# A change to a kernel

A Trainium2 kernel in Tile for eight cores. Each change is traced through the code before it is run; then its result is given, and at the end why.

## The inputs

From the reference program:

~~~python
kernel_name = 'mk_hybrid_d1_jaxref_r8_21788d'
~~~

The reference program's inputs, by name, type and shape, before any split over the cores:

~~~text
L0_attn_a_x: bfloat16 [2, 1024, 256]
L0_attn_a_wq: bfloat16 [256, 256]
L0_attn_a_wk: bfloat16 [256, 64]
L0_attn_a_wv: bfloat16 [256, 64]
L0_attn_a_wo: bfloat16 [256, 256]
L0_attn_b_Wq: bfloat16 [256, 256]
L0_attn_b_bq: bfloat16 [256]
L0_attn_b_Wk: bfloat16 [256, 256]
L0_attn_b_bk: bfloat16 [256]
L0_attn_b_Wv: bfloat16 [256, 256]
L0_attn_b_bv: bfloat16 [256]
L0_attn_b_Wo: bfloat16 [256, 256]
L0_attn_b_bo: bfloat16 [256]
L0_ffn_w_gate_up: bfloat16 [2048, 256]
L0_ffn_w_down: bfloat16 [256, 1024]
~~~

## The kernel

This version passes the check below.

~~~python
from itertools import chain
import ml_dtypes
import numpy as np
import concourse.bass as bass
import concourse.tile as tile
from concourse import mybir
BF = mybir.dt.bfloat16
F32 = mybir.dt.float32
F16 = mybir.dt.float16
ACTF = mybir.ActivationFunctionType
ALU = mybir.AluOpType
AX = mybir.AxisListType
NEG = -1.0e30
PARTS = ((0, 192), (192, 256))
NSUB = (2, 1)
BANKS = (((0, 3, 5), (1, 2, 4)), (tuple(range(8)),))
def pieces(part, bank):
    lo, hi = PARTS[part]
    out, off = [], 0
    for j in BANKS[part][bank]:
        q0 = max(lo, 32 * j)
        out.append((j, off, q0 - lo, hi - q0))
        off += hi - q0
    return out, off
def _f16(a):
    return np.ascontiguousarray(a).astype(np.float16)
def _tables():
    freq = 10000.0 ** (-(np.arange(4) * (2.0 / 8)))
    row = np.arange(128) % 32
    d, quad = row // 4, row % 4
    sign = np.where(d % 2 == 0, -1.0, 1.0)
    def tab(pos, is_b):
        ph = pos[None, :] * freq[d // 2][:, None]
        return np.where(is_b[:, None], sign[:, None] * np.sin(ph), np.cos(ph))
    tk = tab(np.arange(1024).astype(np.float64), quad % 2 == 1)
    percore = np.zeros((4, 128, 256))
    mask = np.zeros((4, 128, 288))
    kap = np.arange(128)
    tau = np.arange(128) % 32
    kb = 4 * (kap % 32) + kap // 32
    for i in range(4):
        percore[i] = tab(4.0 * np.arange(256) + i, quad >= 2)
        mask[i, :, 0:128] = np.where(kap[None] <= 4 * tau[:, None] + i, 0, NEG)
        mask[i, :, 128:256] = np.where(kb[None] <= 4 * tau[:, None] + i, 0, NEG)
        mask[i, :, 256:288] = tau[:, None] == np.arange(32)[None]
    return _f16(tk), _f16(percore), mask.astype(ml_dtypes.bfloat16)
def drive(main, side):
    for _ in main:
        next(side, None)
def drain(gen):
    for _ in gen:
        pass
def input_shard_spec():
    return {"L0_attn_a_x": ("core_a", None, None)}
def kernel(tc, ins, outs):
    _Kernel(tc, ins, outs).run()
class _Kernel:
    def __init__(self, tc, ins, outs):
        self.tc, self.nc, self.ins, self.out = tc, tc.nc, ins, outs[0]
    def run(self):
        tc, nc = self.tc, self.nc
        with (
            tc.sbuf_pool(name="const", bufs=1) as cp,
            tc.sbuf_pool(name="work", bufs=2) as wp,
            tc.psum_pool(name="ps", bufs=1) as pp,
            tc.tile_pool(name="dram", bufs=1, space=bass.MemoryType.DRAM) as dp,
            nc.allow_non_contiguous_dma(reason="small bias loads"),
        ):
            self.cp, self.wp, self.pp, self.dp = cp, wp, pp, dp
            self.loads()
            self.acc = pp.tile([128, 2, 256], F32, name="acc", tag="acc", bufs=1)
            self.nacc = 0
            self.pend = []
            self.done = 0
            with tc.manual_schedule(engines={mybir.EngineType.PE, mybir.EngineType.DVE, mybir.EngineType.Activation}):
                self.body()
    def body(self):
        side = chain(self.project_a(), self.tail_a(0), self.tail_a(1))
        next(side)
        drive(self.attention_a(0), side)
        drive(self.attention_a(1), side)
        self.flush()
        while not self.sent[0]:
            next(side)
        drain(self.project_b(0))
        side = chain(side, self.tail_b(0), self.tail_b(1))
        drive(self.attention_b(0), side)
        self.flush()
        while not self.sent[1]:
            next(side)
        drain(self.project_b(1))
        drive(self.attention_b(1), side)
        self.flush()
        drain(side)
    def loads(self):
        nc, cp, ins = self.nc, self.cp, self.ins
        tk_np, pc_np, mk_np = _tables()
        mk_d = nc.inline_tensor(mk_np, "masks")
        tk_d = nc.inline_tensor(tk_np, "rope_k")
        pc_d = nc.inline_tensor(pc_np, "percore")
        id_d = nc.inline_tensor(_f16(np.eye(128)), "ident")
        self.pid = nc.partition_id()
        self.i = i = self.pid % 4
        self.b = self.pid // 4
        x = ins["L0_attn_a_x"]
        self.x_all = cp.tile([128, 8, 256], BF, name="x_all")
        xv = x[0].rearrange("(j p) d -> p j d", p=128)
        self.w3 = cp.tile([128, 2, 384], BF, name="w3")
        self.xT = cp.tile([128, 2, 1024], BF, name="xT")
        self.tk = cp.tile([128, 1024], F16, name="tk")
        self.pc = cp.tile([128, 256], F16, name="pc")
        self.mk = cp.tile([128, 288], BF, name="mk")
        self.ident = cp.tile([128, 128], F16, name="ident")
        nc.sync.dma_start(out=self.x_all[:, 0:4], in_=xv[:, 0:4])
        for k, (n, a, b) in enumerate((("wk", 256, 320), ("wq", 0, 256), ("wv", 320, 384))):
            nc.scalar.dma_start(out=self.w3[:, :, a:b], in_=ins["L0_attn_a_" + n].rearrange("(c p) n -> p c n", p=128))
        nc.sync.dma_start(out=self.x_all[:, 4:8], in_=xv[:, 4:8])
        nc.sync.dma_start_transpose(out=self.xT[:, :, 0:768], in_=x[0, 0:768])
        nc.scalar.dma_start(out=self.ident[:], in_=id_d[:])
        nc.scalar.dma_start(out=self.tk[:], in_=tk_d[:])
        nc.sync.dma_start_transpose(out=self.xT[:, :, 768:1024], in_=x[0, 768:1024])
        nc.gpsimd.dma_start(
            out=self.pc[:], in_=pc_d[bass.ds(i, 1)].rearrange("o p f -> (o p) f")
        )
        nc.gpsimd.dma_start(
            out=self.mk[:], in_=mk_d[bass.ds(i, 1)].rearrange("o p f -> (o p) f")
        )
        self.ones = cp.tile([128, 128], BF, name="ones")
        nc.vector.memset(self.ones[:], 1.0 / 256)
        self.vauga = cp.tile([128, 8, 8, 32], BF, name="vauga")
        nc.vector.memset(self.vauga[:], 1.0)
        self.wox = cp.tile([128, 8, 256], BF, name="wox")
        nc.vector.memset(self.wox[:], 0.0)
        zero = cp.tile([128, 1024], BF, name="zero")
        nc.vector.memset(zero[:], 0.0)
        self.on = [cp.tile([128, 8, 32], F16, name=f"on{k}") for k in range(2)]
        for t in self.on:
            nc.vector.memset(t[:], 0.0)
        self.eps = cp.tile([128, 1], F32, name="eps")
        nc.vector.memset(self.eps[:], 1e-5)
        self.half = cp.tile([128, 2], F32, name="half")
        nc.vector.memset(self.half[:], -0.5)
        self.bqk = cp.tile([128, 2, 4], BF, name="bqk")
        nc.vector.memset(self.bqk[:], 0.0)
        self.identb = cp.tile([128, 128], BF, name="identb")
        nc.gpsimd.tensor_copy(self.identb[:], self.ident[:])
        self.x_own = []
        self.x2 = [None, None]
        self.hG = [None, None]
        self.sent = [False, False]
        self.KTb = cp.tile([128, 4, 1024], F16, name="KTb")
        self.QTb = cp.tile([128, 4, 256], F16, name="QTb")
        self.hB = cp.tile([128, 2, 1024], F16, name="hB")
        self.OTb = cp.tile([128, 4, 256], F16, name="OTb")
        self.vaugb = cp.tile([128, 8, 16, 32], BF, name="vaugb")
        self.rs = cp.tile([128, 8], F32, name="rsx")
        wo = ins["L0_attn_a_wo"].rearrange("(L g s d) n -> L g d s n", L=2, g=4, s=4)
        for L in range(2):
            for g in range(4):
                nc.sync.dma_start(out=self.wox[32 * g : 32 * g + 8, 4 * L : 4 * L + 4], in_=wo[L, g])
        self.wgu = cp.tile([128, 2, 2048], BF, name="wgu")
        nc.sync.dma_start_transpose(out=self.wgu[:], in_=ins["L0_ffn_w_gate_up"][:])
        self.wd = cp.tile([128, 8, 256], BF, name="wd")
        nc.sync.dma_start_transpose(out=self.wd[:], in_=ins["L0_ffn_w_down"][:])
        self.wqb, self.wkb = (cp.tile([128, 2, 512], BF, name=n) for n in ("wqb", "wkb"))
        for w, dst in (("Wq", self.wqb), ("Wk", self.wkb)):
            pad = self.dp.tile([16, 32 * 256], BF, name="pad" + w)
            nc.sync.dma_start(out=pad[:].rearrange("h (c f) -> (h c) f", c=8), in_=zero[:, 0:1024])
            nc.sync.dma_start(
                out=pad[:, 0:4096], in_=ins["L0_attn_b_" + w].rearrange("(h d) n -> h (d n)", d=16)
            )
            nc.sync.dma_start_transpose(out=dst[:], in_=pad[:].rearrange("h (d n) -> (h d) n", n=256))
        self.wvb = cp.tile([128, 2, 256], BF, name="wvb")
        nc.sync.dma_start_transpose(out=self.wvb[:], in_=ins["L0_attn_b_Wv"][:])
        pad = self.dp.tile([256, 512], BF, name="padWo")
        nc.sync.dma_start(out=pad[:].rearrange("(p c) f -> p (c f)", p=128), in_=zero[:, 0:1024])
        nc.sync.dma_start(
            out=pad[:].rearrange("n (h r) -> n h r", r=32)[:, :, 0:16],
            in_=ins["L0_attn_b_Wo"].rearrange("n (h d) -> n h d", d=16),
        )
        self.wob = cp.tile([128, 4, 256], BF, name="wob")
        nc.sync.dma_start_transpose(out=self.wob[:], in_=pad[:])
        for k, n in enumerate(("bq", "bk")):
            bv = ins["L0_attn_b_" + n].rearrange("(t g d) -> g d t", t=4, g=4)
            for g in range(4):
                nc.sync.dma_start(out=self.bqk[32 * g : 32 * g + 16, k], in_=bv[g])
        self.bvo = cp.tile([128, 2, 256], BF, name="bvo")
        nc.sync.dma_start(out=self.bvo[:, 0], in_=ins["L0_attn_b_bv"][:].partition_broadcast(128))
        nc.sync.dma_start(out=self.bvo[:, 1], in_=ins["L0_attn_b_bo"][:].partition_broadcast(128))
    def slot(self, shape, dt=F32, name="s"):
        return self.pp.tile(shape, dt, name=name, tag="s", bufs=3)
    def ln_T(self, src, part, tag, dt, dst):
        nc, wp = self.nc, self.wp
        ns = NSUB[part]
        n = (PARTS[part][1] - PARTS[part][0]) // ns
        st = wp.tile([n, ns, 6], F32, name="st" + tag, bufs=1)
        mv = wp.tile([n, ns, 2], F32, name="mv" + tag, bufs=1)
        rs = wp.tile([n, ns], F32, name="rs" + tag, bufs=1)
        h = wp.tile([n, ns, 256], dt, name="h" + tag, bufs=1)
        for k in range(ns):
            nc.vector.bn_stats(st[:, k], src[:, k])
        for k in range(ns):
            nc.vector.bn_aggr(mv[:, k], st[:, k])
        nc.gpsimd.tensor_scalar(rs[:], mv[:, :, 1], 1e-5, None, ALU.add)
        nc.gpsimd.tensor_tensor(rs[:], rs[:], self.half[0:n, 0:ns], ALU.pow)
        yield
        yield
        for k in range(ns):
            nc.vector.tensor_scalar(
                h[:, k], src[:, k], mv[:, k, 0:1], rs[:, k : k + 1], ALU.subtract, ALU.mult
            )
        yield
        ps = self.slot([128, 2, 1024], dt, "tp")
        for k in range(ns):
            for c in range(2):
                nc.tensor.transpose(
                    ps[:, c, n * k : n * k + n], h[:, k, 128 * c : 128 * c + 128], self.ident[0:n, 0:n]
                )
        yield
        nc.vector.tensor_copy(dst[:], ps[:, :, 0 : n * ns])
    def attend(self, part, T, hd, kt, qt, vaug, kv_of, ot, mask, scale):
        banks = BANKS[part]
        for t in range(T):
            half = self.nacc % 2
            self.nacc += 1
            for b in range(len(banks)):
                p = self.scores(part, t, b, kt, qt, mask, scale)
                self.pend.append((part, t, b, p, half, hd, vaug, kv_of, ot, b == len(banks) - 1))
                yield
                if len(self.pend) > 2:
                    self.pv(*self.pend.pop(0))
                yield
    def flush(self):
        while self.pend:
            self.pv(*self.pend.pop(0))
    def scores(self, part, t, b, kt, qt, mask, scale):
        nc, wp = self.nc, self.wp
        lo, hi = PARTS[part]
        pcs, W = pieces(part, b)
        ps = [self.slot([128, 2, 512]) for _ in range(2)]
        for j, off, q0, w in pcs:
            diag = 32 * j >= lo
            for g in range(4 if diag else 0):
                nc.tensor.matmul(
                    ps[g // 2][:, g % 2, off : off + 32],
                    mask[32 * g : 32 * g + 32],
                    self.mk[32 * g : 32 * g + 32, 256:288],
                    start=True,
                    stop=False,
                    skip_group_check=True,
                )
            for g in range(4):
                nc.tensor.matmul(
                    ps[g // 2][:, g % 2, off : off + w],
                    kt(g, t, j),
                    qt[32 * g : 32 * g + 32, t, lo + q0 : hi],
                    start=not diag,
                    stop=True,
                    skip_group_check=True,
                )
        out = []
        for pair in range(2):
            p = wp.tile([128, 2, W], BF, name="p", tag=f"p{part}", bufs=8)
            nc.scalar.activation(p[:], ps[pair][:, :, 0:W], ACTF.Exp, scale=scale)
            out.append(p)
        return out
    def pv(self, part, t, b, p, half, hd, vaug, kv_of, ot, last):
        nc, wp = self.nc, self.wp
        lo, hi = PARTS[part]
        nq = hi - lo
        acc = self.acc[:, half]
        jl = hi // 32 - 1
        pcs, W = pieces(part, b)
        for j, off, q0, w in pcs:
            for g in range(4):
                nc.tensor.matmul(
                    acc[32 * g : 32 * g + 32, q0:nq],
                    vaug[:, j, kv_of(g, t)],
                    p[g // 2][:, g % 2, off : off + w],
                    start=(j == 0),
                    stop=(j == jl),
                    skip_group_check=True,
                )
        if not last:
            return
        nb = nq // 32
        tr = wp.tile([128, nb, 32], F32, name="tr", tag=f"tr{part}")
        nc.vector.transpose(tr[:].rearrange("p a b -> p (a b)"), acc[:, 0:nq])
        rl = wp.tile([128, nb, 1], F32, name="rl", tag=f"rl{part}")
        nc.vector.reciprocal(rl[:], tr[:, :, hd : hd + 1])
        on = self.on[t % 2]
        nc.vector.tensor_tensor(
            on[:, 0:nb, 0:hd], tr[:, :, 0:hd], rl[:].to_broadcast([128, nb, hd]), ALU.mult
        )
        nc.vector.transpose(ot[:, t, lo:hi], on[:, 0:nb].rearrange("p a b -> p (a b)"))
        self.done += 1
    def out_proj(self, part, T, first, ot, w):
        lo, hi = PARTS[part]
        ns = NSUB[part]
        n = (hi - lo) // ns
        y = None
        for t in range(T):
            while self.done <= first + t:
                yield
            yield
            if y is None:
                y = self.pp.tile([n, ns, 256], F32, name="y", tag="y", bufs=1)
            for a in range(ns):
                self.nc.tensor.matmul(
                    y[:, a],
                    ot[:, t, lo + n * a : lo + n * a + n],
                    w[:, t],
                    start=(t == 0 and a == 0),
                    stop=(t == T - 1),
                    skip_group_check=True,
                )
        return y
    def norm_ffn(self, x, part, dst, tag):
        nc, wp, pp = self.nc, self.wp, self.pp
        ns = NSUB[part]
        nq = PARTS[part][1] - PARTS[part][0]
        n = nq // ns
        hT = wp.tile([128, 2, nq], F16, name="hT" + tag, bufs=1)
        yield from self.ln_T(x, part, tag, F16, hT)
        yield
        hm = wp.tile([128, 8, nq], BF, name="hm" + tag, bufs=1)
        nb = 512 // (2 * nq)
        y = pp.tile([n, ns, 256], F32, name="y", tag="y", bufs=1)
        def down(ms, me):
            for m in range(ms, me):
                for a in range(ns):
                    nc.tensor.matmul(
                        y[:, a],
                        hm[:, m, n * a : n * a + n],
                        self.wd[:, m],
                        start=(m == 0 and a == 0),
                        stop=(m == 7),
                        skip_group_check=True,
                    )
        def gating(ps, sl, m0, th):
            nbk = sl.stop - sl.start
            L = nb * nq
            sg = wp.tile([128, nbk, L], F32, name="sg", tag=f"sg{part}")
            nc.vector.scalar_tensor_tensor(sg[:], th[:], 1.0, ps[:, sl, 0:L], ALU.add, ALU.mult)
            ms = m0 + sl.start * nb
            nc.vector.tensor_tensor(
                hm[:, ms : ms + nbk * nb].rearrange("p (b m) q -> p b (m q)", b=nbk),
                sg[:], ps[:, sl, L : 2 * L], ALU.mult,
            )
            return ms, ms + nbk * nb
        later = []
        for m0 in range(0, 8, 2 * nb):
            ps = self.slot([128, 2, 512], F32, "gu")
            v = ps[:, :, 0 : 2 * nb * nq].rearrange("p b (k m q) -> p b k m q", k=2, m=nb)
            for b in range(2):
                for mm in range(nb):
                    m = m0 + b * nb + mm
                    for k in range(2):
                        for c in range(2):
                            nc.tensor.matmul(
                                v[:, b, k, mm],
                                self.wgu[:, c, 1024 * k + 128 * m : 1024 * k + 128 * m + 128],
                                hT[:, c],
                                start=(c == 0),
                                stop=(c == 1),
                            )
            todo = []
            for sl in [slice(0, 2)] if nb == 1 else [slice(0, 1), slice(1, 2)]:
                th = wp.tile([128, sl.stop - sl.start, nb * nq], F32, name="th", tag=f"th{part}")
                nc.scalar.activation(th[:], ps[:, sl, 0 : nb * nq], ACTF.Tanh, scale=0.5)
                todo.append((ps, sl, m0, th))
            yield
            later += [gating(*q) for q in todo]
            yield
            while len(later) > 1:
                down(*later.pop(0))
        while later:
            down(*later.pop(0))
        yield
        nc.vector.scalar_tensor_tensor(dst[:], y[:], 0.5, x[:], ALU.mult, ALU.add)
    def project_a(self):
        nc, cp, wp = self.nc, self.cp, self.wp
        x = self.ins["L0_attn_a_x"]
        cm = self.slot([128, 384])
        for c in range(2):
            nc.tensor.matmul(cm[:], self.ones[:], self.w3[:, c], start=(c == 0), stop=(c == 1))
        wck = cp.tile([128, 2, 128], F16, name="wck")
        wcq = cp.tile([128, 2, 256], F16, name="wcq")
        def stats(a, b):
            mv = wp.tile([128, b - a, 2], F32, name="mvx", tag=f"mvx{a}", bufs=1)
            st = wp.tile([128, b - a, 6], F32, name="stx", tag=f"stx{a}", bufs=1)
            for j in range(a, b):
                nc.vector.bn_stats(st[:, j - a], self.x_all[:, j])
                nc.vector.bn_aggr(mv[:, j - a], st[:, j - a])
            return mv
        rs = self.rs
        tkr = cp.tile([128, 1024], F16, name="tkr")
        pcr = cp.tile([128, 256], F16, name="pcr")
        xTo = cp.tile([128, 2, 256], BF, name="xTo")
        def rstd(a, b, mv):
            nc.scalar.activation(rs[:, a:b], mv[:, :, 1], ACTF.Sqrt, bias=self.eps[:])
            nc.vector.reciprocal(rs[:, a:b], rs[:, a:b])
            rh = wp.tile([128, 2, b - a], BF, name="rh", tag=f"rh{a}", bufs=1)
            nc.vector.tensor_copy(rh[:, 0], rs[:, a:b])
            nc.vector.tensor_tensor(rh[:, 1], rs[:, a:b], rh[:, 0], ALU.subtract)
            bc = self.slot([128, 8, 128])
            for j in range(a, b):
                for h in range(2):
                    nc.tensor.matmul(
                        bc[:, j],
                        rh[:, h, j - a : j - a + 1].to_broadcast([128, 128]),
                        self.identb[:],
                        start=(h == 0),
                        stop=(h == 1),
                    )
            bcf = bc[:].rearrange("p j f -> p (j f)")
            nc.vector.tensor_tensor(
                tkr[:, 128 * a : 128 * b], self.tk[:, 128 * a : 128 * b], bcf[:, 128 * a : 128 * b], ALU.mult
            )
            nc.vector.tensor_tensor(
                pcr[:, 32 * a : 32 * b], self.pc[:, 32 * a : 32 * b], self.owned(bcf[:, 128 * a : 128 * b]), ALU.mult
            )
        mv0 = stats(0, 6)
        nc.vector.tensor_tensor(
            wck[:], self.w3[:, :, 256:], cm[:, 256:].unsqueeze(1).to_broadcast([128, 2, 128]), ALU.subtract
        )
        nc.vector.tensor_tensor(
            wcq[:], self.w3[:, :, 0:256], cm[:, 0:256].unsqueeze(1).to_broadcast([128, 2, 256]), ALU.subtract
        )
        wkx = cp.tile([128, 2, 2, 4, 8, 4], F16, name="wkx")
        for c in range(2):
            o = wkx[:, c].rearrange("p L g d (r q) -> p (L g d) r q", r=2)
            w = wck[:, c, 0:64]
            nc.scalar.copy(o[:, :, :, 0], w.unsqueeze(2).to_broadcast([128, 64, 2]))
            oe = wkx[:, c].rearrange("p L g (e f) (r q) -> p (L g e) f r q", f=2, r=2)
            we = w.rearrange("p (e f) -> p e f", f=2)
            for f in range(2):
                nc.scalar.copy(oe[:, :, f, :, 1], we[:, :, 1 - f : 2 - f].to_broadcast([128, 32, 2]))
        wqx = cp.tile([128, 2, 2, 4, 4, 8, 4], F16, name="wqx")
        for s in range(4):
            o = wqx[:, :, :, s].rearrange("p c L g d q -> p (c L) g d q")
            w = wcq[:].rearrange("p c (L g s d) -> p (c L) g s d", L=2, g=4, s=4)[:, :, :, s]
            nc.gpsimd.tensor_copy(o[:, :, :, :, 0:2], w.unsqueeze(4).to_broadcast([128, 4, 4, 8, 2]))
            we = w.rearrange("p k g (e f) -> p k g e f", f=2)
            oe = o.rearrange("p k g (e f) q -> p k g e f q", f=2)
            for f in range(2):
                nc.gpsimd.tensor_copy(
                    oe[:, :, :, :, f, 2:4], we[:, :, :, :, 1 - f : 2 - f].to_broadcast([128, 4, 4, 4, 2])
                )
        for c in range(2):
            nc.scalar.copy(xTo[:, c, 0:192], self.owned(self.xT[:, c, 0:768]))
        rstd(0, 6, mv0)
        KT = self.KTa = cp.tile([128, 2, 1024], F16, name="KTa")
        QT = self.QTa = cp.tile([128, 8, 256], F16, name="QTa")
        self.OTa = cp.tile([128, 8, 256], F16, name="OTa")
        def keys(L):
            ps = self.slot([128, 2, 512], F32, "kps")
            for n in range(2):
                for c in range(2):
                    nc.tensor.matmul(
                        ps[:, n, 0:384],
                        wkx[:, c, L].rearrange("p g d q -> p (g d q)"),
                        self.xT[:, c, 384 * n : 384 * n + 384],
                        start=(c == 0),
                        stop=(c == 1),
                    )
            nc.vector.tensor_tensor(
                KT[:, L, 0:768].rearrange("p (n w) -> p n w", n=2),
                ps[:, :, 0:384],
                tkr[:, 0:768].rearrange("p (n w) -> p n w", n=2),
                ALU.mult,
            )
        def queries(t0, n, part):
            lo, hi = PARTS[part]
            ps = self.slot([128, n, hi - lo], F32, "qps")
            for k in range(n):
                L, s = divmod(t0 + k, 4)
                for c in range(2):
                    nc.tensor.matmul(
                        ps[:, k],
                        wqx[:, c, L, s].rearrange("p g d q -> p (g d q)"),
                        xTo[:, c, lo:hi],
                        start=(c == 0),
                        stop=(c == 1),
                    )
            nc.vector.tensor_tensor(
                QT[:, t0 : t0 + n, lo:hi],
                ps[:],
                pcr[:, lo:hi].unsqueeze(1).to_broadcast([128, n, hi - lo]),
                ALU.mult,
            )
        def values(a, b):
            vps = self.slot([128, 8, 64], F32, "vps")
            for j in range(a, b):
                for c in range(2):
                    nc.tensor.matmul(
                        vps[:, j],
                        self.xT[:, c, 128 * j : 128 * j + 128],
                        wck[:, c, 64:128],
                        start=(c == 0),
                        stop=(c == 1),
                    )
            nc.vector.tensor_tensor(
                self.vauga[:, a:b, :, 0:8],
                vps[:, a:b].rearrange("p j (k d) -> p j k d", d=8),
                rs[:, a:b].unsqueeze(2).unsqueeze(3).to_broadcast([128, b - a, 8, 8]),
                ALU.mult,
            )
        keys(0)
        queries(0, 2, 0)
        yield
        values(0, 6)
        yield
        queries(2, 2, 0)
        yield
        keys(1)
        yield
        queries(4, 2, 0)
        yield
        queries(6, 2, 0)
        mv1 = stats(6, 8)
        for part, (lo, hi) in enumerate(PARTS):
            ns = NSUB[part]
            n = (hi - lo) // ns
            t = cp.tile([n, ns, 256], BF, name=f"x_own{part}")
            xo = x.rearrange("o (t r) d -> (o r) t d", r=4)
            for a in range(ns):
                nc.gpsimd.dma_start(
                    out=t[:, a],
                    in_=xo[bass.ds(self.i, 1), lo + n * a : lo + n * a + n].rearrange("o t d -> (o t) d"),
                )
            self.x_own.append(t)
        for _ in range(8):
            yield
        for c in range(2):
            nc.gpsimd.tensor_copy(xTo[:, c, 192:256], self.owned(self.xT[:, c, 768:1024]))
        nc.vector.tensor_scalar(rs[:, 6:8], mv1[:, :, 1], 1e-5, None, ALU.add)
        nc.gpsimd.tensor_tensor(rs[:, 6:8], rs[:, 6:8], self.half[:], ALU.pow)
        nc.gpsimd.memset(self.vaugb[:], 1.0)
        rh = wp.tile([128, 2, 2], BF, name="rh", tag="rh6", bufs=1)
        nc.vector.tensor_copy(rh[:, 0], rs[:, 6:8])
        nc.vector.tensor_tensor(rh[:, 1], rs[:, 6:8], rh[:, 0], ALU.subtract)
        for _ in range(4):
            yield
        bc = self.slot([128, 2, 128])
        for j in range(2):
            for h in range(2):
                nc.tensor.matmul(
                    bc[:, j],
                    rh[:, h, j : j + 1].to_broadcast([128, 128]),
                    self.identb[:],
                    start=(h == 0),
                    stop=(h == 1),
                )
        bcf = bc[:].rearrange("p j f -> p (j f)")
        nc.vector.tensor_tensor(tkr[:, 768:], self.tk[:, 768:], bcf, ALU.mult)
        nc.vector.tensor_tensor(pcr[:, 192:], self.pc[:, 192:], self.owned(bcf), ALU.mult)
        yield
        values(6, 8)
        yield
        ps = self.slot([128, 2, 256], F32, "kps")
        for L in range(2):
            for c in range(2):
                nc.tensor.matmul(
                    ps[:, L],
                    wkx[:, c, L].rearrange("p g d q -> p (g d q)"),
                    self.xT[:, c, 768:1024],
                    start=(c == 0),
                    stop=(c == 1),
                )
        nc.vector.tensor_tensor(
            KT[:, :, 768:], ps[:], tkr[:, 768:].unsqueeze(1).to_broadcast([128, 2, 256]), ALU.mult
        )
        yield
        queries(0, 8, 1)
    def owned(self, ap):
        return ap.rearrange("p (t r) -> p t r", r=4)[:, :, bass.ds(self.i, 1)].rearrange("p t o -> p (t o)")
    def attention_a(self, part):
        KT = self.KTa
        return self.attend(
            part, 8, 8,
            lambda g, t, j: KT[32 * g : 32 * g + 32, t // 4, 128 * j : 128 * j + 128],
            self.QTa, self.vauga, lambda g, t: 4 * (t // 4) + g, self.OTa,
            self.mk[:, 0:128], 8 ** -0.5,
        )
    def tail_a(self, part):
        nc, cp, wp = self.nc, self.cp, self.wp
        lo, hi = PARTS[part]
        nq, ns = hi - lo, NSUB[part]
        n = nq // ns
        y = yield from self.out_proj(part, 8, 8 * part, self.OTa, self.wox)
        x1 = cp.tile([n, ns, 256], F32, name=f"x1_{part}")
        nc.vector.tensor_tensor(x1[:], y[:], self.x_own[part][:], ALU.add)
        x2 = self.x2[part] = cp.tile([n, ns, 256], F32, name=f"x2_{part}")
        yield from self.norm_ffn(x1, part, x2, f"f1{part}")
        hT3 = cp.tile([128, 2, nq], F16, name=f"hT3_{part}")
        yield from self.ln_T(x2, part, f"l3{part}", F16, hT3)
        hG = cp.tile([128, 8, 2 * nq], F16, name=f"hG{part}")
        self.bcast(hG, hT3[:].rearrange("p c f -> p (c f)"), f"h{part}")
        self.hG[part] = hG
        self.sent[part] = True
        QT = self.QTb
        for t2 in range(2):
            ps = self.slot([128, 2, 512], F32, "qb")
            for k in range(2):
                t = 2 * t2 + k
                for c in range(2):
                    nc.tensor.matmul(
                        ps[:, k, 0:nq],
                        self.wqb[:, c, 128 * t : 128 * t + 128],
                        hT3[:, c],
                        start=(c == 0),
                        stop=(c == 1),
                    )
            nc.vector.tensor_tensor(
                QT[:, 2 * t2 : 2 * t2 + 2, lo:hi],
                ps[:, :, 0:nq],
                self.bqk[:, 0, 2 * t2 : 2 * t2 + 2].unsqueeze(2).to_broadcast([128, 2, nq]),
                ALU.add,
            )
    def project_b(self, part):
        nc = self.nc
        lo, hi = PARTS[part]
        hG, KT, hB = self.hG[part], self.KTb, self.hB
        j0, j1 = lo // 32, hi // 32
        src = hG[:, bass.ds(self.b * 4, 4)].rearrange("p r (c j f) -> p r c j f", c=2, f=32)
        for c in range(2):
            nc.vector.tensor_copy(
                hB[:, c, 128 * j0 : 128 * j1].rearrange("p (j r f) -> p j r f", r=4, f=32),
                src[:, :, c].rearrange("p r j f -> p j r f"),
            )
        nk = 128 * (j1 - j0)
        w = min(nk, 384)
        def keys(t):
            ps = self.slot([128, 2, 512], F32, "kb")
            for m in range(nk // w):
                for c in range(2):
                    nc.tensor.matmul(
                        ps[:, m, 0:w],
                        self.wkb[:, c, 128 * t : 128 * t + 128],
                        hB[:, c, 128 * j0 + w * m : 128 * j0 + w * m + w],
                        start=(c == 0),
                        stop=(c == 1),
                    )
            o = KT[:, t, 128 * j0 : 128 * j1].rearrange("p (m w) -> p m w", w=w)
            if part == 1 and t % 2:
                nc.scalar.activation(o, ps[:, 0 : nk // w, 0:w], ACTF.Identity, bias=self.bqk[:, 1, t : t + 1])
            else:
                nc.vector.tensor_scalar(o, ps[:, 0 : nk // w, 0:w], self.bqk[:, 1, t : t + 1], None, ALU.add)
        def values(a, b):
            ps = self.slot([128, 4, 256], F32, "vb")
            for j in range(a, b):
                for c in range(2):
                    nc.tensor.matmul(
                        ps[:, j - a],
                        hB[:, c, 128 * j : 128 * j + 128],
                        self.wvb[:, c],
                        start=(c == 0),
                        stop=(c == 1),
                    )
            nc.vector.tensor_tensor(
                self.vaugb[:, a:b, :, 0:16],
                ps[:, 0 : b - a].rearrange("p k (h d) -> p k h d", d=16),
                self.bvo[:, 0].rearrange("p (h d) -> p h d", d=16).unsqueeze(1).to_broadcast([128, b - a, 16, 16]),
                ALU.add,
            )
        keys(0)
        yield
        if part == 0:
            values(0, 3)
            yield
            values(3, 6)
        else:
            values(6, 8)
        for t in range(1, 4):
            yield
            keys(t)
    def bcast(self, every, mine, stream):
        n = mine.shape[0]
        with self.tc.collective(
            replica_groups=[list(range(8))], shared_outs=[every[:]], sems=1, stream=stream
        ) as cc:
            (recv,) = cc.sems
            cc.remote_dma_broadcast_einops(every[:], mine, remote_sem=recv, repeat="R p f -> S p R f")
            cc.wait_inc(recv, 16, acquire=[every[:]])
    def attention_b(self, part):
        KT = self.KTb
        return self.attend(
            part, 4, 16,
            lambda g, t, j: KT[32 * g : 32 * g + 32, t, 128 * j : 128 * j + 128],
            self.QTb, self.vaugb, lambda g, t: 4 * t + g, self.OTb,
            self.mk[:, 128:256], 0.25,
        )
    def tail_b(self, part):
        nc, cp = self.nc, self.cp
        lo, hi = PARTS[part]
        nq, ns = hi - lo, NSUB[part]
        n = nq // ns
        y = yield from self.out_proj(part, 4, 16 + 4 * part, self.OTb, self.wob)
        x2b = cp.tile([n, ns, 256], F32, name=f"x2b{part}")
        nc.gpsimd.tensor_tensor(
            x2b[:], self.x2[part][:], self.bvo[0:n, 1].unsqueeze(1).to_broadcast([n, ns, 256]), ALU.add
        )
        x3 = cp.tile([n, ns, 256], F32, name=f"x3_{part}")
        nc.vector.tensor_tensor(x3[:], y[:], x2b[:], ALU.add)
        xo = cp.tile([n, ns, 256], BF, name=f"xo{part}")
        yield from self.norm_ffn(x3, part, xo, f"f2{part}")
        G = cp.tile([n, 8, ns * 256], BF, name=f"G{part}")
        self.bcast(G, xo[:].rearrange("p a d -> p (a d)"), f"o{part}")
        ov = self.out[:, 4 * lo : 4 * hi].rearrange("b (a p i) d -> b a p i d", a=ns, i=4)
        Gv = G[:].rearrange("p (b i) (a d) -> p b a i d", b=2, a=ns)
        for b in range(2):
            for a in range(ns):
                (nc.sync, nc.scalar)[(a + b) % 2 if ns == 1 else a].dma_start(out=ov[b, a], in_=Gv[:, b, a])
~~~

## The check

Each version is built for the chip and then run in the instruction-level simulator with its race detector on. The run must end, and the outputs must be finite and agree with the reference within bounds. A version can fail by a data race, a semaphore race, a deadlock, NaN or inf, wrong values, a read of memory that it has not written, or a refusal by the build. The simulator fills memory that was never written with NaN and refuses most reads of bytes that still belong to an earlier tile. Tile gives a tile its slot at its first write; tiles of one tag take their slots in the order in which the code first writes them, while other ready work may be reordered; a deadlock over slots is found when the kernel is built.

## Change 1, to the kernel above

~~~diff
--- before.py
+++ after.py
@@ -11,9 +11,10 @@
 ALU = mybir.AluOpType
 AX = mybir.AxisListType
 NEG = -1.0e30
-PARTS = ((0, 192), (192, 256))
+PARTS = ((0, 160), (160, 256))
 NSUB = (2, 1)
-BANKS = (((0, 3, 5), (1, 2, 4)), (tuple(range(8)),))
+SPLIT = PARTS[0][1] // 32
+BANKS = ((tuple(range(5)),), ((0, 1, 2, 7), (3, 4, 5, 6)))
 def pieces(part, bank):
     lo, hi = PARTS[part]
     out, off = [], 0
@@ -44,9 +45,10 @@
         mask[i, :, 128:256] = np.where(kb[None] <= 4 * tau[:, None] + i, 0, NEG)
         mask[i, :, 256:288] = tau[:, None] == np.arange(32)[None]
     return _f16(tk), _f16(percore), mask.astype(ml_dtypes.bfloat16)
-def drive(main, side):
+def drive(main, *sides):
     for _ in main:
-        next(side, None)
+        for side in sides:
+            next(side, None)
 def drain(gen):
     for _ in gen:
         pass
@@ -72,26 +74,32 @@
             self.nacc = 0
             self.pend = []
             self.done = 0
-            with tc.manual_schedule(engines={mybir.EngineType.PE, mybir.EngineType.DVE, mybir.EngineType.Activation}):
+            self.ybusy = False
+            with tc.manual_schedule(engines={mybir.EngineType.PE, mybir.EngineType.DVE, mybir.EngineType.Activation, mybir.EngineType.Pool}):
                 self.body()
     def body(self):
-        side = chain(self.project_a(), self.tail_a(0), self.tail_a(1))
-        next(side)
-        drive(self.attention_a(0), side)
-        drive(self.attention_a(1), side)
+        proj = self.project_a()
+        next(proj)
+        first = chain(self.tail_a(0), self.project_b(0))
+        drive(self.attention_a(0), proj, first)
+        drain(proj)
+        drive(self.attention_a(1), first)
         self.flush()
-        while not self.sent[0]:
-            next(side)
-        drain(self.project_b(0))
-        side = chain(side, self.tail_b(0), self.tail_b(1))
-        drive(self.attention_b(0), side)
+        second = self.tail_a(1)
+        for _ in first:
+            next(second)
+        drive(self.attention_b(0), second)
         self.flush()
-        while not self.sent[1]:
-            next(side)
-        drain(self.project_b(1))
-        drive(self.attention_b(1), side)
+        drain(second)
+        first = self.tail_b(0)
+        proj = self.project_b(1)
+        next(proj)
+        drive(self.attention_b(1), proj, first)
         self.flush()
-        drain(side)
+        second = self.tail_b(1)
+        for _ in second:
+            next(first, None)
+        drain(first)
     def loads(self):
         nc, cp, ins = self.nc, self.cp, self.ins
         tk_np, pc_np, mk_np = _tables()
@@ -99,6 +107,7 @@
         tk_d = nc.inline_tensor(tk_np, "rope_k")
         pc_d = nc.inline_tensor(pc_np, "percore")
         id_d = nc.inline_tensor(_f16(np.eye(128)), "ident")
+        idb_d = nc.inline_tensor(np.eye(128).astype(ml_dtypes.bfloat16), "identb")
         self.pid = nc.partition_id()
         self.i = i = self.pid % 4
         self.b = self.pid // 4
@@ -111,14 +120,17 @@
         self.pc = cp.tile([128, 256], F16, name="pc")
         self.mk = cp.tile([128, 288], BF, name="mk")
         self.ident = cp.tile([128, 128], F16, name="ident")
-        nc.sync.dma_start(out=self.x_all[:, 0:4], in_=xv[:, 0:4])
+        S = SPLIT
+        nc.sync.dma_start(out=self.x_all[:, 0:S], in_=xv[:, 0:S])
         for k, (n, a, b) in enumerate((("wk", 256, 320), ("wq", 0, 256), ("wv", 320, 384))):
             nc.scalar.dma_start(out=self.w3[:, :, a:b], in_=ins["L0_attn_a_" + n].rearrange("(c p) n -> p c n", p=128))
-        nc.sync.dma_start(out=self.x_all[:, 4:8], in_=xv[:, 4:8])
-        nc.sync.dma_start_transpose(out=self.xT[:, :, 0:768], in_=x[0, 0:768])
-        nc.scalar.dma_start(out=self.ident[:], in_=id_d[:])
+        nc.sync.dma_start_transpose(out=self.xT[:, :, 0 : 128 * S], in_=x[0, 0 : 128 * S])
+        self.identb = cp.tile([128, 128], BF, name="identb")
+        nc.scalar.dma_start(out=self.identb[:], in_=idb_d[:])
         nc.scalar.dma_start(out=self.tk[:], in_=tk_d[:])
-        nc.sync.dma_start_transpose(out=self.xT[:, :, 768:1024], in_=x[0, 768:1024])
+        nc.sync.dma_start(out=self.x_all[:, S:8], in_=xv[:, S:8])
+        nc.sync.dma_start_transpose(out=self.xT[:, :, 128 * S :], in_=x[0, 128 * S :])
+        nc.sync.dma_start(out=self.ident[:], in_=id_d[:])
         nc.gpsimd.dma_start(
             out=self.pc[:], in_=pc_d[bass.ds(i, 1)].rearrange("o p f -> (o p) f")
         )
@@ -127,23 +139,22 @@
         )
         self.ones = cp.tile([128, 128], BF, name="ones")
         nc.vector.memset(self.ones[:], 1.0 / 256)
-        self.vauga = cp.tile([128, 8, 8, 32], BF, name="vauga")
-        nc.vector.memset(self.vauga[:], 1.0)
-        self.wox = cp.tile([128, 8, 256], BF, name="wox")
-        nc.vector.memset(self.wox[:], 0.0)
-        zero = cp.tile([128, 1024], BF, name="zero")
-        nc.vector.memset(zero[:], 0.0)
-        self.on = [cp.tile([128, 8, 32], F16, name=f"on{k}") for k in range(2)]
-        for t in self.on:
-            nc.vector.memset(t[:], 0.0)
         self.eps = cp.tile([128, 1], F32, name="eps")
         nc.vector.memset(self.eps[:], 1e-5)
-        self.half = cp.tile([128, 2], F32, name="half")
+        self.half = cp.tile([128, 8], F32, name="half")
         nc.vector.memset(self.half[:], -0.5)
+        self.vauga = cp.tile([128, 8, 8, 32], BF, name="vauga")
+        nc.vector.memset(self.vauga[:, :, :, 8:32], 1.0)
+        warm = self.pp.tile([128, 128], F32, name="warm", tag="s", bufs=3)
+        for _ in range(60):
+            nc.tensor.matmul(warm[:], self.ones[:], self.ones[:], start=True, stop=True)
+        zero = cp.tile([128, 1024], BF, name="zero")
+        nc.gpsimd.memset(zero[:], 0.0)
+        self.on = [cp.tile([128, 8, 32], F16, name=f"on{k}") for k in range(2)]
         self.bqk = cp.tile([128, 2, 4], BF, name="bqk")
-        nc.vector.memset(self.bqk[:], 0.0)
-        self.identb = cp.tile([128, 128], BF, name="identb")
-        nc.gpsimd.tensor_copy(self.identb[:], self.ident[:])
+        self.wox = cp.tile([128, 8, 256], BF, name="wox")
+        for t in (self.wox, *self.on, self.bqk):
+            nc.gpsimd.memset(t[:], 0.0)
         self.x_own = []
         self.x2 = [None, None]
         self.hG = [None, None]
@@ -304,6 +315,9 @@
                 yield
             yield
             if y is None:
+                while self.ybusy:
+                    yield
+                self.ybusy = True
                 y = self.pp.tile([n, ns, 256], F32, name="y", tag="y", bufs=1)
             for a in range(ns):
                 self.nc.tensor.matmul(
@@ -325,6 +339,9 @@
         yield
         hm = wp.tile([128, 8, nq], BF, name="hm" + tag, bufs=1)
         nb = 512 // (2 * nq)
+        while self.ybusy:
+            yield
+        self.ybusy = True
         y = pp.tile([n, ns, 256], F32, name="y", tag="y", bufs=1)
         def down(ms, me):
             for m in range(ms, me):
@@ -378,6 +395,7 @@
             down(*later.pop(0))
         yield
         nc.vector.scalar_tensor_tensor(dst[:], y[:], 0.5, x[:], ALU.mult, ALU.add)
+        self.ybusy = False
     def project_a(self):
         nc, cp, wp = self.nc, self.cp, self.wp
         x = self.ins["L0_attn_a_x"]
@@ -389,44 +407,47 @@
         def stats(a, b):
             mv = wp.tile([128, b - a, 2], F32, name="mvx", tag=f"mvx{a}", bufs=1)
             st = wp.tile([128, b - a, 6], F32, name="stx", tag=f"stx{a}", bufs=1)
-            for j in range(a, b):
-                nc.vector.bn_stats(st[:, j - a], self.x_all[:, j])
-                nc.vector.bn_aggr(mv[:, j - a], st[:, j - a])
+            for j in range(a, b + 1):
+                if j < b:
+                    nc.vector.bn_stats(st[:, j - a], self.x_all[:, j])
+                if j > a:
+                    nc.vector.bn_aggr(mv[:, j - a - 1], st[:, j - a - 1])
             return mv
         rs = self.rs
         tkr = cp.tile([128, 1024], F16, name="tkr")
         pcr = cp.tile([128, 256], F16, name="pcr")
         xTo = cp.tile([128, 2, 256], BF, name="xTo")
-        def rstd(a, b, mv):
-            nc.scalar.activation(rs[:, a:b], mv[:, :, 1], ACTF.Sqrt, bias=self.eps[:])
-            nc.vector.reciprocal(rs[:, a:b], rs[:, a:b])
+        def spread(a, b):
             rh = wp.tile([128, 2, b - a], BF, name="rh", tag=f"rh{a}", bufs=1)
             nc.vector.tensor_copy(rh[:, 0], rs[:, a:b])
             nc.vector.tensor_tensor(rh[:, 1], rs[:, a:b], rh[:, 0], ALU.subtract)
             bc = self.slot([128, 8, 128])
-            for j in range(a, b):
+            for j in range(b - a):
                 for h in range(2):
                     nc.tensor.matmul(
                         bc[:, j],
-                        rh[:, h, j - a : j - a + 1].to_broadcast([128, 128]),
+                        rh[:, h, j : j + 1].to_broadcast([128, 128]),
                         self.identb[:],
                         start=(h == 0),
                         stop=(h == 1),
                     )
-            bcf = bc[:].rearrange("p j f -> p (j f)")
+            return bc[:, 0 : b - a].rearrange("p j f -> p (j f)")
+        def tables(a, b, bcf):
+            nc.vector.tensor_tensor(tkr[:, 128 * a : 128 * b], self.tk[:, 128 * a : 128 * b], bcf, ALU.mult)
             nc.vector.tensor_tensor(
-                tkr[:, 128 * a : 128 * b], self.tk[:, 128 * a : 128 * b], bcf[:, 128 * a : 128 * b], ALU.mult
-            )
-            nc.vector.tensor_tensor(
-                pcr[:, 32 * a : 32 * b], self.pc[:, 32 * a : 32 * b], self.owned(bcf[:, 128 * a : 128 * b]), ALU.mult
-            )
-        mv0 = stats(0, 6)
+                pcr[:, 32 * a : 32 * b], self.pc[:, 32 * a : 32 * b], self.owned(bcf), ALU.mult
+            )
+        mv0 = stats(0, SPLIT)
+        nc.scalar.activation(rs[:, 0:SPLIT], mv0[:, :, 1], ACTF.Sqrt, bias=self.eps[:])
+        nc.vector.reciprocal(rs[:, 0:SPLIT], rs[:, 0:SPLIT])
+        bcf = spread(0, SPLIT)
         nc.vector.tensor_tensor(
             wck[:], self.w3[:, :, 256:], cm[:, 256:].unsqueeze(1).to_broadcast([128, 2, 128]), ALU.subtract
         )
         nc.vector.tensor_tensor(
             wcq[:], self.w3[:, :, 0:256], cm[:, 0:256].unsqueeze(1).to_broadcast([128, 2, 256]), ALU.subtract
         )
+        tables(0, SPLIT, bcf)
         wkx = cp.tile([128, 2, 2, 4, 8, 4], F16, name="wkx")
         for c in range(2):
             o = wkx[:, c].rearrange("p L g d (r q) -> p (L g d) r q", r=2)
@@ -447,9 +468,9 @@
                 nc.gpsimd.tensor_copy(
                     oe[:, :, :, :, f, 2:4], we[:, :, :, :, 1 - f : 2 - f].to_broadcast([128, 4, 4, 4, 2])
                 )
+        n0 = PARTS[0][1]
         for c in range(2):
-            nc.scalar.copy(xTo[:, c, 0:192], self.owned(self.xT[:, c, 0:768]))
-        rstd(0, 6, mv0)
+            nc.scalar.copy(xTo[:, c, 0:n0], self.owned(self.xT[:, c, 0 : 4 * n0]))
         KT = self.KTa = cp.tile([128, 2, 1024], F16, name="KTa")
         QT = self.QTa = cp.tile([128, 8, 256], F16, name="QTa")
         self.OTa = cp.tile([128, 8, 256], F16, name="OTa")
@@ -458,16 +479,16 @@
             for n in range(2):
                 for c in range(2):
                     nc.tensor.matmul(
-                        ps[:, n, 0:384],
+                        ps[:, n, 0 : 2 * n0],
                         wkx[:, c, L].rearrange("p g d q -> p (g d q)"),
-                        self.xT[:, c, 384 * n : 384 * n + 384],
+                        self.xT[:, c, 2 * n0 * n : 2 * n0 * n + 2 * n0],
                         start=(c == 0),
                         stop=(c == 1),
                     )
             nc.vector.tensor_tensor(
-                KT[:, L, 0:768].rearrange("p (n w) -> p n w", n=2),
-                ps[:, :, 0:384],
-                tkr[:, 0:768].rearrange("p (n w) -> p n w", n=2),
+                KT[:, L, 0 : 4 * n0].rearrange("p (n w) -> p n w", n=2),
+                ps[:, :, 0 : 2 * n0],
+                tkr[:, 0 : 4 * n0].rearrange("p (n w) -> p n w", n=2),
                 ALU.mult,
             )
         def queries(t0, n, part):
@@ -506,19 +527,6 @@
                 rs[:, a:b].unsqueeze(2).unsqueeze(3).to_broadcast([128, b - a, 8, 8]),
                 ALU.mult,
             )
-        keys(0)
-        queries(0, 2, 0)
-        yield
-        values(0, 6)
-        yield
-        queries(2, 2, 0)
-        yield
-        keys(1)
-        yield
-        queries(4, 2, 0)
-        yield
-        queries(6, 2, 0)
-        mv1 = stats(6, 8)
         for part, (lo, hi) in enumerate(PARTS):
             ns = NSUB[part]
             n = (hi - lo) // ns
@@ -530,49 +538,52 @@
                     in_=xo[bass.ds(self.i, 1), lo + n * a : lo + n * a + n].rearrange("o t d -> (o t) d"),
                 )
             self.x_own.append(t)
-        for _ in range(8):
-            yield
+        nc.gpsimd.memset(self.vaugb[:, :, :, 16:32], 1.0)
+        keys(0)
+        queries(0, 2, 0)
+        yield
+        values(0, SPLIT)
+        yield
+        queries(2, 2, 0)
+        yield
+        mv1 = stats(SPLIT, 8)
+        yield
+        keys(1)
+        yield
+        queries(4, 2, 0)
+        yield
+        queries(6, 2, 0)
+        yield
         for c in range(2):
-            nc.gpsimd.tensor_copy(xTo[:, c, 192:256], self.owned(self.xT[:, c, 768:1024]))
-        nc.vector.tensor_scalar(rs[:, 6:8], mv1[:, :, 1], 1e-5, None, ALU.add)
-        nc.gpsimd.tensor_tensor(rs[:, 6:8], rs[:, 6:8], self.half[:], ALU.pow)
-        nc.gpsimd.memset(self.vaugb[:], 1.0)
-        rh = wp.tile([128, 2, 2], BF, name="rh", tag="rh6", bufs=1)
-        nc.vector.tensor_copy(rh[:, 0], rs[:, 6:8])
-        nc.vector.tensor_tensor(rh[:, 1], rs[:, 6:8], rh[:, 0], ALU.subtract)
-        for _ in range(4):
-            yield
-        bc = self.slot([128, 2, 128])
-        for j in range(2):
-            for h in range(2):
-                nc.tensor.matmul(
-                    bc[:, j],
-                    rh[:, h, j : j + 1].to_broadcast([128, 128]),
-                    self.identb[:],
-                    start=(h == 0),
-                    stop=(h == 1),
-                )
-        bcf = bc[:].rearrange("p j f -> p (j f)")
-        nc.vector.tensor_tensor(tkr[:, 768:], self.tk[:, 768:], bcf, ALU.mult)
-        nc.vector.tensor_tensor(pcr[:, 192:], self.pc[:, 192:], self.owned(bcf), ALU.mult)
-        yield
-        values(6, 8)
-        yield
-        ps = self.slot([128, 2, 256], F32, "kps")
+            nc.gpsimd.tensor_copy(xTo[:, c, n0:], self.owned(self.xT[:, c, 4 * n0 :]))
+        nc.gpsimd.tensor_scalar(rs[:, SPLIT:], mv1[:, :, 1], 1e-5, None, ALU.add)
+        nc.gpsimd.tensor_tensor(rs[:, SPLIT:], rs[:, SPLIT:], self.half[:, SPLIT:], ALU.pow)
+        yield
+        yield
+        bcf = spread(SPLIT, 8)
+        yield
+        tables(SPLIT, 8, bcf)
+        yield
+        values(SPLIT, 8)
+        yield
+        ps = self.slot([128, 2, 512], F32, "kps")
+        nk = 4 * (256 - n0)
         for L in range(2):
             for c in range(2):
                 nc.tensor.matmul(
-                    ps[:, L],
+                    ps[:, L, 0:nk],
                     wkx[:, c, L].rearrange("p g d q -> p (g d q)"),
-                    self.xT[:, c, 768:1024],
+                    self.xT[:, c, 4 * n0 :],
                     start=(c == 0),
                     stop=(c == 1),
                 )
         nc.vector.tensor_tensor(
-            KT[:, :, 768:], ps[:], tkr[:, 768:].unsqueeze(1).to_broadcast([128, 2, 256]), ALU.mult
-        )
-        yield
-        queries(0, 8, 1)
+            KT[:, :, 4 * n0 :], ps[:, :, 0:nk], tkr[:, 4 * n0 :].unsqueeze(1).to_broadcast([128, 2, nk]), ALU.mult
+        )
+        yield
+        queries(0, 4, 1)
+        yield
+        queries(4, 4, 1)
     def owned(self, ap):
         return ap.rearrange("p (t r) -> p t r", r=4)[:, :, bass.ds(self.i, 1)].rearrange("p t o -> p (t o)")
     def attention_a(self, part):
@@ -591,6 +602,7 @@
         y = yield from self.out_proj(part, 8, 8 * part, self.OTa, self.wox)
         x1 = cp.tile([n, ns, 256], F32, name=f"x1_{part}")
         nc.vector.tensor_tensor(x1[:], y[:], self.x_own[part][:], ALU.add)
+        self.ybusy = False
         x2 = self.x2[part] = cp.tile([n, ns, 256], F32, name=f"x2_{part}")
         yield from self.norm_ffn(x1, part, x2, f"f1{part}")
         hT3 = cp.tile([128, 2, nq], F16, name=f"hT3_{part}")
@@ -621,6 +633,8 @@
     def project_b(self, part):
         nc = self.nc
         lo, hi = PARTS[part]
+        for _ in range(5 if part == 0 else 0):
+            yield
         hG, KT, hB = self.hG[part], self.KTb, self.hB
         j0, j1 = lo // 32, hi // 32
         src = hG[:, bass.ds(self.b * 4, 4)].rearrange("p r (c j f) -> p r c j f", c=2, f=32)
@@ -630,7 +644,7 @@
                 src[:, :, c].rearrange("p r j f -> p j r f"),
             )
         nk = 128 * (j1 - j0)
-        w = min(nk, 384)
+        w = nk // 2 if nk > 512 else nk
         def keys(t):
             ps = self.slot([128, 2, 512], F32, "kb")
             for m in range(nk // w):
@@ -643,7 +657,7 @@
                         stop=(c == 1),
                     )
             o = KT[:, t, 128 * j0 : 128 * j1].rearrange("p (m w) -> p m w", w=w)
-            if part == 1 and t % 2:
+            if t % 2 == 0:
                 nc.scalar.activation(o, ps[:, 0 : nk // w, 0:w], ACTF.Identity, bias=self.bqk[:, 1, t : t + 1])
             else:
                 nc.vector.tensor_scalar(o, ps[:, 0 : nk // w, 0:w], self.bqk[:, 1, t : t + 1], None, ALU.add)
@@ -669,9 +683,9 @@
         if part == 0:
             values(0, 3)
             yield
-            values(3, 6)
+            values(3, 5)
         else:
-            values(6, 8)
+            values(5, 8)
         for t in range(1, 4):
             yield
             keys(t)
@@ -703,6 +717,7 @@
         )
         x3 = cp.tile([n, ns, 256], F32, name=f"x3_{part}")
         nc.vector.tensor_tensor(x3[:], y[:], x2b[:], ALU.add)
+        self.ybusy = False
         xo = cp.tile([n, ns, 256], BF, name=f"xo{part}")
         yield from self.norm_ffn(x3, part, xo, f"f2{part}")
         G = cp.tile([n, 8, ns * 256], BF, name=f"G{part}")
~~~

### Trace

Step 1. The hunks in order.
- `PARTS` becomes (0,160),(160,256), `BANKS` is regrouped, and `SPLIT` = 5.
- `drive` takes several sides.
- `run`/`body` add `ybusy`, put Pool under manual order and interleave generators anew.
- `loads` splits DMAs at 5, loads `identb` by DMA, shrinks the `vauga` memset, adds a `warm` PSUM tile of tag "s", moves memsets to Pool and widens `half` to 8.
- `out_proj`, `norm_ffn` and the tails gate tag "y" by `ybusy`.
- `project_a` is split into `spread` and `tables`, with ranges from `n0` and `x_own` loaded earlier.
- `project_b` gets five leading yields, new widths and ScalarE on even t.

Step 2. Do the score pieces fit a bank?
Part 0, j=0..4: widths 160,128,96,64,32, sum 480, under 512.
Part 1, bank 0: 96,96,96 and j=7 with 32, sum 320. Bank 1: 96,96, then j=5 96 and j=6 64, sum 352.
`ps[g // 2][:, g % 2, ...]` gives each g, hence each row tile, its own bank. On a diagonal the mask matmul has `start=True` and the key matmul does not. The Trainium skill's PSUM page says the first clears the bits of the whole bank, so the first 32 columns accumulate and the rest overwrite. Earlier pieces in the bank are complete by then, so losing their bits does no harm.

Step 3. Does `pv` initialise and finish its accumulator?
Start is j==0, first in both parts' order, with q0=0 and full widths 160 and 96. In part 1 `stop` falls on j=7 in bank 0, before bank 1's matmuls. The same PSUM page records no observable effect for `last_mm`, and `skip_group_check=True` is set. The VectorE read waits for `last`, which is b=1.
The two halves of `acc` share one bank, so a start in one clears the other's bits. `pend` is first-in first-out, so one half's chain ends before the next starts.

Step 4. Norm and FFN shapes.
Part 0: n=80, nb = 512//320 = 1, four trips. `y` is [80,2,256] F32 = 2 KiB, one bank. The start at a=0 clears quadrants 0 to 2, covering a=1 too.
Part 1: n=96, nb = 512//192 = 2, trips m0=0 and 4. `v` uses 384 columns per bank and L=192. Gating covers `hm` 0:2, 2:4, 4:6, 6:8. `down` consumes only ranges already gated, and m reaches 7.
The transposes write 80 columns at offsets 0 and 80 in F16; the even count and 160-byte offset keep the word pairs aligned.

Step 5. PSUM total: "s" 3×2 banks, `acc` 1, `y` 1, which is 8. `warm` takes an "s" slot, is written from `ones` after its memset, and is never read. `cm` and `bc` take the other two slots, and `cm`'s readers are emitted before `keys(0)` asks for a fourth tile. `bc` [128,8,128] is two banks and j=4 starts the second, so no matmul crosses a boundary.

Step 6. Are the narrowed initialisations complete?
`vauga` 8:32 is memset, and 0:8 is filled by `values(0, SPLIT)` and `values(SPLIT, 8)`. `vaugb` 16:32 is memset, and 0:16 comes from (0,3),(3,5),(5,8). `wox`, `bqk` and `zero` are cleared before their DMAs in the code. `bc[:, 0 : b - a]` is exactly what `spread` wrote. `half[:, SPLIT:]` is three columns, matching `rs[:, SPLIT:]`.

Step 7. `project_a` against `attention_a(0)`, 16 yields.
Before the drive: `keys(0)`, `queries(0, 2, 0)` and `x_own`. Side steps: 1 `values`, 2 queries 2–3, 3 `stats`, 4 `keys(1)`, 5 queries 4–5, 6 queries 6–7.
Scores t=2 come after step 4, and t=4 after step 8. The first `pv` comes after step 5, with `values` emitted. `spread` falls at step 9, `tables` at 10, and the last queries at 14. Part 1's data is therefore emitted before `attention_a(1)`.
Widths: keys 320 per bank, the remainder 384 per bank; queries of part 1 use 4×96=384 floats, one bank.

Step 8. Does `for _ in first: next(second)` raise StopIteration, `next` having no default?
After `attention_a(0)`, `done` is 6. Steps of `first` in `attention_a(1)`, 32 yields: `out_proj` ends at step 5, ln_T through 8, hT copy at 9, four FFN trips 10–17, the last `down` at 18, result at 19, second ln_T to 22, broadcast and QTb at 23. `project_b(0)` idles through 27, then copies hB and runs keys(0) at 28, values at 29 and 30, keys(1) at 31, keys(2) at 32.
The `for` then emits keys(3) and ends with no body trip. Even otherwise, `second` has about 22 yields to give. All KTb columns of part 0 precede `attention_b(0)`.

Step 9. Can `ybusy` spin for ever or let two `y` tiles cross?
Through `drain(second)` only one tail is live at a time, and each sets False after its VectorE read of `y`. At the end `tail_b(0)` has taken 16 steps in `attention_b(1)`, holding `y` inside its last FFN trip. The closing loop alternates: `tail_b(1)` yields on `while self.ybusy` while `next(first, None)` advances through steps 17, 18 and 19, where False is set. `tail_b(1)` writes its `y` after that. The old reader always precedes the new writer in program order.

Step 10. `project_b(1)` beside `attention_b(1)`: `next(proj)` emits hB and keys(0); steps 1–4 emit values, keys(1), keys(2), keys(3). Scores t=1 come after step 4, the first `pv` after step 5. `hG[1]` exists because `drain(second)` finished. Widths are 2×320 and 384; `hB`, `KT` and `src` split into 5 and 3 blocks.

Step 11. Slots of "s" across yields: `tp`, `gu` and the `bc` of step 9 hold one each. During `attention_a(0)` the tail is in `out_proj` and holds none; in `attention_b(1)` `project_b` holds none. So one is held plus two for scores, within three. `p` has 8 buffers against at most 3 entries of 2.

Step 12. Pool in program order: its ops wait on VectorE results or loads emitted earlier. Each core's broadcast depends on its own tail and precedes the hG read, so no cycle between cores appears. Which engine carries the collective's wait is not printed. No Pool op touches PSUM; the new ScalarE read of `kb` may.

Step 13. Partition count 80: x_own rows lo+80a, output view (a p i) with 2·80·4=640, broadcast of `xo` from 80 partitions. 80 is divisible by 16. Any further limit in the broadcast builder is not printed.

Step 14. DMA transposes take 640 and 384 rows, multiples of 16, destination offset 1280 bytes, 32-byte aligned, both on sync. `p0` grows as `p1` shrinks, so space hardly moves.

Step 15. No fault is found. The riskiest new access is `tail_b(1)`'s first write of `y` while `tail_b(0)` is unfinished; `while self.ybusy:` closes it. Left over are the 80-partition broadcast and Pool's manual order around the collective. The forecast is a pass.

Verdict before the run: it passes the check (chance of passing: 82 in 100).

### Result

The version passed the check.

## Why change 1 passed

A near version deadlocked:

~~~text
concourse.bass_interp.DeadlockException: Deadlock detected!
Tile y_2868 (needed by I-2869, InstMatmult from kernel.py::317) is waiting for a slot of tag 'y' (without tag= or offset=, a tile's tag is its name) of pool 'ps' (bufs=1); all of that tag's slots are held by y_2619.
If the tiles on a line above must be live at the same time, raise bufs= for their tag or give some of them another tag.
Core 0, ins I-2870, InstMatmult from kernel.py::340 deadlocked waiting for instruction I-2869, InstMatmult from kernel.py::317 to start in instruction I-2870
[cut]
~~~

From that version to this one:

~~~diff
--- before.py
+++ after.py
@@ -75,4 +75,5 @@
             self.pend = []
             self.done = 0
+            self.ybusy = False
             with tc.manual_schedule(engines={mybir.EngineType.PE, mybir.EngineType.DVE, mybir.EngineType.Activation, mybir.EngineType.Pool}):
                 self.body()
@@ -92,5 +93,7 @@
         drain(second)
         first = self.tail_b(0)
-        drive(self.attention_b(1), self.project_b(1), first)
+        proj = self.project_b(1)
+        next(proj)
+        drive(self.attention_b(1), proj, first)
         self.flush()
         second = self.tail_b(1)
@@ -313,4 +316,7 @@
             yield
             if y is None:
+                while self.ybusy:
+                    yield
+                self.ybusy = True
                 y = self.pp.tile([n, ns, 256], F32, name="y", tag="y", bufs=1)
             for a in range(ns):
@@ -334,4 +340,7 @@
         hm = wp.tile([128, 8, nq], BF, name="hm" + tag, bufs=1)
         nb = 512 // (2 * nq)
+        while self.ybusy:
+            yield
+        self.ybusy = True
         y = pp.tile([n, ns, 256], F32, name="y", tag="y", bufs=1)
         def down(ms, me):
@@ -387,4 +396,5 @@
         yield
         nc.vector.scalar_tensor_tensor(dst[:], y[:], 0.5, x[:], ALU.mult, ALU.add)
+        self.ybusy = False
     def project_a(self):
         nc, cp, wp = self.nc, self.cp, self.wp
@@ -593,4 +603,5 @@
         x1 = cp.tile([n, ns, 256], F32, name=f"x1_{part}")
         nc.vector.tensor_tensor(x1[:], y[:], self.x_own[part][:], ALU.add)
+        self.ybusy = False
         x2 = self.x2[part] = cp.tile([n, ns, 256], F32, name=f"x2_{part}")
         yield from self.norm_ffn(x1, part, x2, f"f1{part}")
@@ -707,4 +718,5 @@
         x3 = cp.tile([n, ns, 256], F32, name=f"x3_{part}")
         nc.vector.tensor_tensor(x3[:], y[:], x2b[:], ALU.add)
+        self.ybusy = False
         xo = cp.tile([n, ns, 256], BF, name=f"xo{part}")
         yield from self.norm_ffn(x3, part, xo, f"f2{part}")
~~~

The weakest place is the closing loop, `for _ in second:` with `next(first, None)`, where two tails share tag "y" with `bufs=1`. `tail_b(0)` gets 16 steps in `attention_b(1)`. They end inside its last FFN trip (m0=6), with its `y` partly written and more `down` calls to come.

In this version, `tail_b(1)` spends its second and third steps in `out_proj`'s `while self.ybusy:`. Between its first and fourth steps, `first` gates, emits the last two `down` calls, and then reads `y` and sets `self.ybusy = False`. The fourth step writes the new `y`. The clears after `x1` and `x3` keep `norm_ffn`'s own gate from spinning.

Without those lines, the second step of `tail_b(1)` emits one `out_proj` matmul (`ns` is 1) ahead of the remaining `down` matmuls. The near version's message fits. I-2869 needs the slot for y_2868, y_2619 holds it, and the next instruction, I-2870, waits for I-2869 to start. The hunk headers of the diff put line 317 of the near version at the matmul of `out_proj` and line 340 at the matmul of `down`, so I-2869 is the former and I-2870 the latter. By the step count y_2619 is the FFN tile of `tail_b(0)`, since no other two tails overlap in the near version. PE is under `manual_schedule`, so the matmuls that would let y_2619 be released stand behind the one waiting for its slot.

The diff's other change, `next(proj)`, touches no `y` tile. It emits the `hB` copy and `keys(0)` of `project_b(1)` before the first scores of `attention_b(1)`, which in the near version were emitted ahead of them. The message does not report that separate fault.

The rule, from the code and the message: with one slot, every access to the old tile on the engine that first writes the new tile must come before that write in a fixed engine order.

On a chip. No chip run of this version is shown, and a pass in the simulator leaves that open.

The trace in hindsight. The forecast was right. Step 9 decided it: its count of 16 steps and the release at step 19 agree with the code, and the near version's message is consistent with the crossing it describes. Step 13's builder limit on 80 partitions and step 12's doubt about Pool order around the collective rested on unprinted lines. The pass settles both for the simulator. As called here, without `block_collective=True`, `cc.wait_inc` executes nothing and holds no engine; later accesses to `every` wait for the count.

To carry over. When generators sharing a one-slot PSUM tag are interleaved under a manual engine order, count the steps to the point where the second first writes its tile. Check that every access to the first tile, its final read included, is emitted before that.
